# A change to a kernel

A Trainium2 kernel in raw Bass. Each change is traced through the code before it is run; then its result is given, and at the end why.

## The inputs

From the reference program:

~~~python
kernel_name = 'mk_gnn_resnorm_d2_gnn_r8_dfe0d1'
~~~

The reference program's inputs, by name, type and shape:

~~~text
x: float32 [12500, 64]
src: int32 [400000]
dst: int32 [400000]
edge_attr_32: float32 [400000, 32]
L0_gnn_u: float32 [16, 1]
L0_gnn_W1: float32 [97, 128]
L0_gnn_b1: float32 [128]
L0_gnn_W2: float32 [128, 64]
L0_gnn_b2: float32 [64]
L1_gnn_W1: float32 [64, 128]
L1_gnn_b1: float32 [128]
L1_gnn_W2: float32 [128, 64]
L1_gnn_b2: float32 [64]
~~~

## The kernel

This version passes the check below. Parts that the changes do not touch are left out, as marked.

~~~python
from contextlib import ExitStack
import concourse.bass as bass
from concourse import mybir
F32, BF16, I32 = mybir.dt.float32, mybir.dt.bfloat16, mybir.dt.int32
ALU = mybir.AluOpType
ACT = mybir.ActivationFunctionType
AX = mybir.AxisListType.X
P = 128
N, E = 12500, 400000
COLS = E // P
W = -(-N // P)
NPAD = W * P
LASTROWS = N - (W - 1) * P
D, A, HID = 64, 32, 128
ROW = A + 1
GT = 5
GROUPS = COLS // GT
SJ = 125
SCHUNKS = COLS // SJ
CJ = 25
CHUNKS = COLS // CJ
SW = 7
STEPS = W // SW
BIG = 3.4e38
EPS = 1e-5
assert E % P == 0 and GROUPS * GT == COLS and GROUPS % 2 and SCHUNKS % 2 and CHUNKS % 2 and STEPS * SW == W
def paired(eng, count, body):
    pairs = count // 2
    body(0, 0, 0)
    body(1, 1, 0)
    with eng.Fori(1, pairs) as i:
        body(i * 2, 0, i)
        body(i * 2 + 1, 1, i)
    if count % 2:
        body(count - 1, 0, pairs)
def build(nc, x, src, dst, attr, u, w1, b1, w2, b2, v1, c1, v2, c2, out):
    with ExitStack() as ctx:
        def sb(name, shape, dt=F32):
            return ctx.enter_context(nc.sbuf_tensor(name, shape, dt))
        def pair(name, shape, dt=F32):
            return [sb(f"{name}{h}", shape, dt) for h in range(2)]
        def sem(name):
            return ctx.enter_context(nc.semaphore(name))
        def dram(name, shape):
            return nc.dram_tensor(name, shape, F32, kind="Internal").ap()
# ... lines 46 to 49 left out
        def node_view(t):
            return t.rearrange("(w l) f -> l w f", l=P)
        def edge_view(t, first=0):
            return t[first:first + E, :].rearrange("(p j) f -> p (j f)", p=P)
        ps = ctx.enter_context(nc.psum_tensor("ps", [P, 8 * 512], F32))
        ps_src = ps[:, 0:W]
        ps_dst = ps[:, 512:512 + W]
        ps_small = [ps[:, 1024:1024 + W], ps[:, 1024 + P:1024 + P + W]]
        ps_lot = ps[:, 1024:1024 + GT * P // 2].bitcast(BF16)
        ps_same = ps[:, 1536:1536 + GT * P]
        ps_rank = [ps[:, 2560 + 512 * h:2560 + 512 * h + GT * W] for h in range(2)]
        HALF = SW * P // 2
        ps_cat = ps[:, 1536:1536 + SW * P]
        ps_hid = [ps[:, 2560 + 512 * h:2560 + 512 * h + HALF] for h in range(2)]
        ps_node = ps[:, 3584:3584 + SW * D]
        ps_turn = ps[:, 0:512]
        diff = sb("diff", [P, P], I32)
        col_i = sb("col_i", [P, P], I32)
        col = sb("col", [P, P], BF16)
        ident = sb("ident", [P, P])
        ident_b = sb("ident_b", [P, P], BF16)
        before = sb("before", [P, P])
# ... lines 72 to 81 left out
        part = [arena[:, (k + 1) * COLS:(k + 2) * COLS].bitcast(I32) for k in range(4)]
        INLEN = (SJ + 1) * ROW
        arena2 = sb("arena2", [P, 2 * INLEN])
        keys = arena2[:, 0:2 * COLS].bitcast(BF16).rearrange("p (j k) -> p j k", k=4)
        scan_in = [arena2[:, h * INLEN:(h + 1) * INLEN] for h in range(2)]
        got_rows = [arena2[:, h * CJ * D:(h + 1) * CJ * D].rearrange("p (j f) -> p j f", f=D) for h in range(2)]
        src_i = sb("src_i", [P, COLS], I32)
        cont = sb("cont", [P, COLS])
        stage = pair("stage", [P, GT, 4], BF16)
        stage_f = pair("stage_f", [P, GT, 4])
        lo = pair("lo", [P, GT, P], BF16)
        hi = pair("hi", [P, GT, W], BF16)
        dlo = pair("dlo", [P, GT, P], BF16)
        dhi = pair("dhi", [P, GT, W], BF16)
        lot_b = sb("lot_b", [P, GT * P], BF16)
        lot_f = sb("lot_f", [P, GT * P])
        same = sb("same", [P, GT, P], BF16)
        snap = pair("snap", [P, W])
        picked = sb("picked", [P, GT, W])
        rank = pair("rank", [P, GT], I32)
        attr_in = pair("attr_in", [P, GT, A])
        rows = pair("rows", [P, GT, ROW])
# ... lines 104 to 112 left out
        base = sb("base", [P, W])
# ... lines 114 to 119 left out
        xs = sb("xs", [P, W, D])
        corr = pair("corr", [P, SW, D])
        cat = pair("cat", [P, SW, 3 * A])
        cat_t = sb("cat_t", [3 * A, SW * P])
        hid = sb("hid", [P, SW * P])
        mid = sb("mid", [P, SW, D])
        sq = sb("sq", [P, SW, D])
        res = pair("res", [P, SW, D])
        stat = sb("stat", [P, 4, SW])
        whole = pair("whole", [P, 1])
        edge_key = [sb(f"edge_key{k}", [P, 3]) for k in range(2)]
# ... lines 131 to 148 left out
        s_src, s_dst, s_x, s_w, s_iota, s_const, s_init, s_keep = (sem(n) for n in (
            "s_src", "s_dst", "s_x", "s_w", "s_iota", "s_const", "s_init", "s_keep"))
        s_part, s_keys, s_xready, s_xpad = (sem(n) for n in ("s_part", "s_keys", "s_xready", "s_xpad"))
        a_zeroed, a_staged, a_onehot, a_used = (sem(n) for n in ("a_zeroed", "a_staged", "a_onehot", "a_used"))
        n_cnt, n_sums, n_chain, n_seed, n_deg, n_root = (sem(n) for n in (
            "n_cnt", "n_sums", "n_chain", "n_seed", "n_deg", "n_root"))
        b_staged, b_onehot, b_used, b_turned, b_copied, b_same, b_masked = (sem(n) for n in (
            "b_staged", "b_onehot", "b_used", "b_turned", "b_copied", "b_same", "b_masked"))
        b_snap, b_state, b_ranked, b_picked, b_pos, b_rows, b_seen = (sem(n) for n in (
            "b_snap", "b_state", "b_ranked", "b_picked", "b_pos", "b_rows", "b_seen"))
        b_attr = [sem(f"b_attr{h}") for h in range(2)]
        b_scat = [[sem(f"b_scat{h}_{k}") for k in range(GT)] for h in range(2)]
        c_in = [sem(f"c_in{h}") for h in range(2)]
# ... lines 162 to 171 left out
        m_link, m_cat, m_turned, m_copied, m_hid, m_relu, m_node, m_chain, m_var, m_root, m_done = (
            sem(n) for n in ("m_link", "m_cat", "m_turned", "m_copied", "m_hid", "m_relu", "m_node",
                             "m_chain", "m_var", "m_root", "m_done"))
# ... lines 175 to 178 left out
        SRC_GROUPS = [313, 312]
        G_HALF = [CHUNKS - CHUNKS // 2, CHUNKS // 2]
        C_HALF = [SCHUNKS - SCHUNKS // 2, SCHUNKS // 2]
        LINKS = COLS - 1
        assert SRC_GROUPS[0] == GROUPS - GROUPS // 2
        INIT = 16 * (3 * STEPS + 3 + 2)
        WLOAD = 16 * 10
        def at_end(g, count):
            return isinstance(g, int) and g == count - 1
        def at_start(g):
            return isinstance(g, int) and g < 2
        @block.sync
        def _(sp):
            sp.dma_start(src_i[:, :], src.rearrange("(p j) -> p j", p=P)).then_inc(s_src, 16)
            sp.dma_start(dst_i, dst.rearrange("(p j) -> p j", p=P)).then_inc(s_dst, 16)
            sp.wait_ge(s_xpad, 1)
            dst_rows = dst.rearrange("(p j a) -> p j a", p=P, a=1)
            sp.dma_start(dst_side[1:P, 0:1], dst_rows[0:P - 1, COLS - 1, :]).then_inc(s_dst, 16)
            sp.dma_start(dst_side[0:P - 1, 1:2], dst_rows[1:P, 0, :]).then_inc(s_dst, 16)
            sp.dma_start(xs[:, 0:W - 1, :],
# ... lines 199 to 217 left out
            def attributes(g, h, i):
                if not at_start(g):
                    sp.wait_ge(b_rows, g - 1)
                sp.dma_start(attr_in[h].rearrange("p t a -> p (t a)"),
                             edge_view(attr)[:, bass.ds(g * (GT * A), GT * A)]).then_inc(b_attr[h], 16)
            paired(sp, GROUPS, attributes)
            for h in range(2):
                for k in range(GT):
                    sp.wait_ge(b_scat[h][k], 16 * SRC_GROUPS[h])
            sp.wait_ge(s_init, INIT)
            sp.dma_start(edge_key[0][:, 2:3], by_src[2:E + 2, :].rearrange("(p j) f -> p j f", p=P)[
                :, COLS - 1, A:A + 1]).then_inc(c_next, 16)
            def scan_load(g, h, i):
                if not at_start(g):
                    sp.wait_ge(c_scan, g - 1)
                sp.dma_start(scan_in[h][:, 0:ROW],
                             edge_view(by_src)[:, bass.ds(g * (SJ * ROW), ROW)]).then_inc(c_in[h], 16)
                sp.dma_start(scan_in[h][:, ROW:INLEN],
                             edge_view(by_src, 1)[:, bass.ds(g * (SJ * ROW), SJ * ROW)]).then_inc(c_in[h], 16)
            paired(sp, SCHUNKS, scan_load)
            def step_load(mode):
                def load(g, h, i):
                    if mode or not at_start(g):
                        sp.wait_ge(m_cat, mode * STEPS + g - 1)
                    sp.dma_start(corr[h][:, :, :],
                                 node_view(correction[mode])[:, bass.ds(g * SW, SW), :]).then_inc(m_corr[h], 16)
                return load
            def step_store(mode):
                def store(g, h, i):
                    sp.wait_ge(m_done, mode * STEPS + g + 1)
                    if mode < 2:
                        sp.dma_start(node_view(table[mode])[:, bass.ds(g * SW, SW), :],
                                     ys[:, bass.ds(g * SW, SW), :]).then_inc(m_store[h], 16)
                    elif at_end(g, STEPS):
                        sp.dma_start(out[g * SW * P:(W - 1) * P, :].rearrange("(w l) f -> l w f", l=P),
                                     res[h][:, 0:SW - 1, :]).then_inc(m_store[h], 16)
                        sp.dma_start(out[(W - 1) * P:N, :], res[h][0:LASTROWS, SW - 1, :]).then_inc(m_store[h], 16)
                    else:
                        sp.dma_start(out[0:(W - 1) * P, :].rearrange("(w l) f -> l w f", l=P)[
                            :, bass.ds(g * SW, SW), :], res[h][:, :, :]).then_inc(m_store[h], 16)
                return store
            def node_io(mode):
                sp.wait_ge(k_scat, 16 * (mode + 1))
                load, store = step_load(mode), step_store(mode)
                load(0, 0, 0)
                def body(g, h, i):
                    load(g + 1, 1 - h, 0)
                    store(g, h, i)
                paired(sp, STEPS - 1, body)
                store(STEPS - 1, 1, 0)
            node_io(0)
            for q in range(2):
                def rows_out(g, h, i):
                    sp.wait_ge(g_chain, g * CJ + (q * LINKS + CJ - 1))
                    sp.dma_start(edge_view(running[q + 1])[:, bass.ds(g * (CJ * D), CJ * D)],
                                 got_rows[h].rearrange("p j f -> p (j f)")).then_inc(g_out[h], 16)
# ... lines 274 to 277 left out
        @block.gpsimd
        def _(pool):
            nc.gpsimd.iota(diff[:, :], [[1, P]], base=0, channel_multiplier=-1).then_inc(s_iota, 1)
            nc.gpsimd.iota(col_i[:, :], [[1, P]], base=0, channel_multiplier=0).then_inc(s_iota, 1)
            def scatter(g, h, i):
                pool.wait_ge(b_pos, g + 1)
                pool.sem_inc(b_seen, 1)
                pool.wait_ge(b_rows, g + 1)
                pool.sem_inc(b_seen, 1)
                for k in range(GT):
                    nc.gpsimd.indirect_dma_start(
                        out=by_src, out_offset=bass.IndirectOffsetOnAxis(ap=rank[h][:, k:k + 1], axis=0),
                        in_=rows[h][:, k, :], in_offset=None).then_inc(b_scat[h][k], 16)
            pool.wait_ge(s_init, INIT)
            paired(pool, GROUPS, scatter)
            def aggregate(mode):
                pool.wait_ge(k_chain, 8 * mode + 8)
                nc.gpsimd.indirect_dma_start(
                    out=correction[mode],
                    out_offset=bass.IndirectOffsetOnAxis(ap=target[min(mode, 1)][:, 0:1], axis=0),
                    in_=carry[:, :], in_offset=None, bounds_check=NPAD - 1,
                    oob_is_err=False).then_inc(k_scat, 16)
                for h in range(2):
                    if mode == 0:
                        pool.wait_ge(c_out[h], 16 * C_HALF[h])
                    else:
                        pool.wait_ge(g_out[h], 16 * mode * G_HALF[h])
                if mode == 0:
                    pool.wait_ge(n_deg, 1)
                for w in range(W):
                    h, k, turn = w // SW % 2, w % SW, mode * STEPS // 2 + w // (2 * SW)
                    if turn:
                        pool.wait_ge(m_got[h][k], 16 * turn)
                    nc.gpsimd.indirect_dma_start(
                        out=agg[:, w, :], out_offset=None, in_=running[mode],
                        in_offset=bass.IndirectOffsetOnAxis(ap=end_row[min(mode, 1)][:, w:w + 1], axis=0),
                    ).then_inc(m_got[h][k], 16)
            aggregate(0)
            for q in range(2):
                for h in range(2):
                    pool.wait_ge(m_store[h], 16 * (q + 1) * (STEPS // 2))
                def gather(g, h, i):
                    pool.wait_ge(g_staged, g + (q * CHUNKS + 1))
                    pool.sem_inc(g_seen, 1)
                    if not at_start(g):
                        pool.wait_ge(g_out[h], i * 16 + 16 * q * G_HALF[h])
                        pool.sem_inc(g_seen, 1)
                        pool.wait_ge(g_chain, g * CJ + (q * LINKS - CJ))
                        pool.sem_inc(g_seen, 1)
                    for k in range(CJ):
                        nc.gpsimd.indirect_dma_start(
                            out=got_rows[h][:, k, :], out_offset=None, in_=table[q],
                            in_offset=bass.IndirectOffsetOnAxis(ap=gidx[h][:, k:k + 1], axis=0),
                            ).then_inc(g_got[h][k], 16)
                paired(pool, CHUNKS, gather)
                aggregate(q + 1)
        @block.scalar
        def _(act):
            def to_keys(k):
                act.wait_ge(s_part, k + 1)
                nc.scalar.copy(keys[:, :, k], part[k]).then_inc(s_keys, 1)
            to_keys(0)
            to_keys(1)
            to_keys(2)
            to_keys(3)
            def group(g, h, i):
                act.wait_ge(b_turned, g + 1)
                if not isinstance(g, int) or g > 0:
                    act.wait_ge(b_ranked, g)
                nc.scalar.copy(lot_b[:, :], ps_lot)
                nc.scalar.copy(lot_f[:, :], ps_lot).then_inc(b_copied, 1)
                act.wait_ge(b_attr[h], i * 16 + 16)
                if not at_start(g):
                    for k in range(GT):
                        act.wait_ge(b_scat[h][k], i * 16)
                nc.scalar.copy(rows[h][:, :, 0:A], attr_in[h][:, :, :])
                nc.scalar.copy(rows[h][:, :, A], src_i[:, bass.ds(g * GT, GT)]).then_inc(b_rows, 1)
                for t in range(GT):
                    act.wait_ge(b_state, g * GT + (t + 1))
                    nc.scalar.copy(snap[(t + h) % 2][:, :], ps_src).then_inc(b_snap, 1)
            paired(act, GROUPS, group)
            act.wait_ge(n_deg, 1)
            nc.scalar.activation(root[:, :], last[:, :], ACT.Sqrt).then_inc(n_root, 1)
            def scan_store(g, h, i):
                act.wait_ge(c_scan, g + 1)
                act.dma_start(edge_view(running[0])[:, bass.ds(g * (SJ * D), SJ * D)],
                              scan_out[h].rearrange("p j f -> p (j f)")).then_inc(c_out[h], 16)
            paired(act, SCHUNKS, scan_store)
            def node_step(mode):
                F = D if mode else 3 * A
                bias = bcol[:, 3:4] if mode else bias0[:, 0:1]
                def step(g, h, i):
                    if mode < 2:
                        act.wait_ge(m_turned, g + (mode * STEPS + 1))
                        nc.scalar.copy(cat_t[0:F, :], ps_cat[0:F, :]).then_inc(m_copied, 1)
                        act.wait_ge(m_hid, g + (mode * STEPS + 1))
                        for e in range(2):
                            last_one = nc.scalar.activation(hid[:, e * HALF:(e + 1) * HALF], ps_hid[e],
                                                            ACT.Relu, bias=bias)
                        last_one.then_inc(m_relu, 1)
                    if mode != 1:
                        act.wait_ge(m_var, g + (mode // 2 * STEPS + 1))
                        nc.scalar.activation(stat[:, 2, :], stat[:, 1, :], ACT.Sqrt).then_inc(m_root, 1)
                paired(act, STEPS, step)
            node_step(0)
            for q in range(2):
                def stage_idx(g, h, i):
                    if q or not at_start(g):
                        act.wait_ge(g_chain, g * CJ + (q * LINKS - CJ - 1))
                    nc.scalar.copy(gidx[h][:, :], src_i[:, bass.ds(g * CJ, CJ)]).then_inc(g_staged, 1)
                paired(act, CHUNKS, stage_idx)
                node_step(q + 1)
        @block.tensor
        def _(pe):
            pe.wait_ge(s_const, 1)
            nc.tensor.matmul(ps_src, zeros_b[:, :], zeros_b[:, 0:W], start=True, stop=False,
                             skip_group_check=True)
            nc.tensor.matmul(ps_dst, zeros_b[:, :], zeros_b[:, 0:W], start=True, stop=False,
                             skip_group_check=True)
            def count(g, h, i):
                pe.wait_ge(a_onehot, g + 1)
                for t in range(GT):
                    mm = nc.tensor.matmul(ps_src, lo[h][:, t, :], hi[h][:, t, :], start=False, stop=False,
                                          skip_group_check=True)
                mm.then_inc(a_used, 1)
            paired(pe, GROUPS, count)
            def prefix(k):
                pe.wait_ge(n_cnt, k + 1)
                nc.tensor.matmul(ps_small[0], before[:, :], cnt[k][:, :], start=True, stop=True)
                nc.tensor.matmul(ps_small[1], ones[:, :], cnt[k][:, :], start=True,
                                 stop=True).then_inc(n_sums, 1)
            prefix(0)
            pe.wait_ge(n_seed, 1)
            nc.tensor.matmul(ps_src, ident[:, :], base[:, :], start=True, stop=False,
                             skip_group_check=True).then_inc(b_state, 1)
            def group(g, h, i):
                pe.wait_ge(b_onehot, g + 1)
                if not isinstance(g, int) or g > 0:
                    pe.wait_ge(b_copied, g)
                for t in range(GT):
                    mm = nc.tensor.transpose(ps_lot[:, t * P:(t + 1) * P], lo[h][:, t, :], ident_b[:, :])
                mm.then_inc(b_turned, 1)
                for t in range(GT):
                    nc.tensor.matmul(ps_dst, dlo[h][:, t, :], dhi[h][:, t, :], start=False, stop=False,
                                     skip_group_check=True)
                pe.wait_ge(b_copied, g + 1)
                for t in range(GT):
                    one = lot_b[:, t * P:(t + 1) * P]
                    mm = nc.tensor.matmul(ps_same[:, t * P:(t + 1) * P], one, one, start=True, stop=True)
                mm.then_inc(b_same, 1)
                for t in range(GT):
                    pe.wait_ge(b_snap, g * GT + (t + 1))
                    nc.tensor.matmul(ps_rank[h][:, t * W:(t + 1) * W], lot_f[:, t * P:(t + 1) * P],
                                     snap[(t + h) % 2][:, :], start=(t == 0), stop=False,
                                     skip_group_check=True)
                    nc.tensor.matmul(ps_src, lo[h][:, t, :], hi[h][:, t, :], start=False, stop=False,
                                     skip_group_check=True).then_inc(b_state, 1)
                pe.wait_ge(b_masked, g + 1)
                for t in range(GT):
                    mm = nc.tensor.matmul(ps_rank[h][:, t * W:(t + 1) * W], same[:, t, :], hi[h][:, t, :],
                                          start=False, stop=(t == GT - 1), skip_group_check=True)
                mm.then_inc(b_ranked, 1)
            paired(pe, GROUPS, group)
            prefix(1)
            def turn(mode):
                pe.wait_ge(k_chain, 8 * mode + 2)
                tail = scan_out[0][:, SJ - 1, :] if mode == 0 else got_rows[0][:, CJ - 1, :]
                nc.tensor.transpose(ps_turn[0:D, 0:P], whole_w[:, :], ident[:, :])
                nc.tensor.transpose(ps_turn[0:D, P:2 * P], tail, ident[:, :]).then_inc(k_turned, 1)
                pe.wait_ge(k_chain, 8 * mode + 7)
                nc.tensor.transpose(ps_turn[:, 2 * P:2 * P + D], carry_t[:, 0:P], ident[0:D, 0:D]
                                    ).then_inc(k_back, 1)
            def node_step(mode):
                F, wa, wb = (D, v1_s, v2_s) if mode else (3 * A, w1_s, w2_s)
                def step(g, h, i):
                    k = g + (mode * STEPS + 1)
                    pe.wait_ge(m_cat, k)
                    for t in range(SW):
                        mm = nc.tensor.transpose(ps_cat[0:3 * A, t * P:(t + 1) * P], cat[h][:, t, :], ident[:, :])
                    mm.then_inc(m_turned, 1)
                    pe.wait_ge(m_copied, k)
                    for e in range(2):
                        mm = nc.tensor.matmul(ps_hid[e], wa[:, :], cat_t[0:F, e * HALF:(e + 1) * HALF],
                                              start=True, stop=True)
                    mm.then_inc(m_hid, 1)
                    pe.wait_ge(m_relu, k)
                    if mode or not (isinstance(g, int) and g == 0):
                        pe.wait_ge(m_done, g + mode * STEPS)
                    for t in range(SW):
                        mm = nc.tensor.matmul(ps_node[:, t * D:(t + 1) * D], hid[:, t * P:(t + 1) * P],
                                              wb[:, :], start=True, stop=True)
                    mm.then_inc(m_node, 1)
                paired(pe, STEPS, step)
            pe.wait_ge(s_w, WLOAD)
            for mode in range(3):
                turn(mode)
# ... lines 474 to 476 left out
        def _(dve):
            V = nc.vector
            V.memset(xs[:, W - 1, :], 0.0)
            V.memset(dst_side[:, :], -1).then_inc(s_xpad, 1)
            V.memset(ones[:, :], 1.0)
            V.memset(zeros_b[:, :], 0.0)
            V.memset(nothing[0][:, :, 0:A], 0.0)
            V.memset(nothing[0][:, :, A:D], -BIG)
            V.memset(nothing[1][:, :, :], 0.0)
            V.memset(carry_t[:, 0:1], 0.0)
            V.memset(sentinel[:, :], -1.0).then_inc(s_keep, 1)
            dve.wait_ge(s_iota, 2)
            for t in (ident, ident_b):
                V.tensor_scalar(t[:, :], diff[:, :], 0.0, None, ALU.is_equal)
            for t in (before, before_b):
                V.tensor_scalar(t[:, :], diff[:, :], 0.0, None, ALU.is_gt)
            V.tensor_copy(col[:, :], col_i[:, :]).then_inc(s_const, 1)
            dve.wait_ge(s_const, 1)
            dve.wait_ge(s_src, 16)
            V.tensor_scalar(part[0], src_i[:, :], P - 1, None, ALU.bitwise_and).then_inc(s_part, 1)
            V.tensor_scalar(part[1], src_i[:, :], 7, None, ALU.logical_shift_right).then_inc(s_part, 1)
            dve.wait_ge(s_dst, 48)
            V.tensor_scalar(part[2], dst_i, P - 1, None, ALU.bitwise_and).then_inc(s_part, 1)
            V.tensor_scalar(part[3], dst_i, 7, None, ALU.logical_shift_right).then_inc(s_part, 1)
            V.tensor_copy(edge_key[1][:, 0:1], dst_i[:, 0:1])
            V.tensor_copy(edge_key[1][:, 1:2], dst_i[:, COLS - 1:COLS])
            V.tensor_copy(edge_key[1][:, 2:3], dst_side[:, 1:2])
            V.tensor_tensor(cont[:, 0:1], dst_i[:, 0:1], dst_side[:, 0:1], ALU.is_equal)
            V.tensor_tensor(cont[:, 1:COLS], dst_i[:, 1:COLS], dst_i[:, 0:COLS - 1],
                            ALU.is_equal).then_inc(s_const, 1)
            dve.wait_ge(s_keys, 4)
            def onehots(g, h, staged, outs, used):
                if not at_start(g):
                    dve.wait_ge(used, g - 1)
                V.tensor_copy(stage_f[h][:, :, :], keys[:, bass.ds(g * GT, GT), :]).then_inc(staged, 1)
                dve.wait_ge(staged, g + 1)
                for k, o, n in outs:
                    for t in range(GT):
                        op = V.tensor_scalar(o[h][:, t, :], col[:, 0:n], stage_f[h][:, t, k:k + 1], None,
                                             ALU.is_equal)
                return op
            def count(g, h, i):
                onehots(g, h, a_staged, ((0, lo, P), (1, hi, W)), a_used).then_inc(a_onehot, 1)
            paired(dve, GROUPS, count)
            chain = [0]
            def link(op):
                chain[0] += 1
                op.then_inc(n_chain, 1)
                dve.wait_ge(n_chain, chain[0])
            def prefix(k, counts):
                V.tensor_copy(cnt[k][:, :], counts).then_inc(n_cnt, 1)
                dve.wait_ge(n_cnt, k + 1)
                dve.wait_ge(n_sums, k + 1)
                link(V.tensor_copy(total[:, :], ps_small[1]))
                link(V.tensor_tensor_scan(incl[:, :], ones[:, 0:W], total[:, :], 0.0, ALU.mult, ALU.add))
                link(V.tensor_tensor(incl[:, :], incl[:, :], total[:, :], ALU.subtract))
                link(V.tensor_tensor(base[:, :], incl[:, :], ps_small[0], ALU.add))
                link(V.tensor_scalar(has[:, :], cnt[k][:, :], 0.0, None, ALU.is_gt))
                link(V.tensor_tensor(last[:, :], base[:, :], cnt[k][:, :], ALU.add))
                link(V.scalar_tensor_tensor(last[:, :], last[:, :], float(-1 - E), has[:, :], ALU.add, ALU.mult))
                link(V.tensor_scalar(end_row[k][:, :], last[:, :], float(E), None, ALU.add))
            dve.wait_ge(a_used, GROUPS)
            prefix(0, ps_src)
            V.tensor_scalar(base[:, :], base[:, :], 1.0, None, ALU.add).then_inc(n_seed, 1)
            link(V.tensor_scalar(inv_cnt[:, :], cnt[0][:, :], 1.0, None, ALU.max))
            link(V.reciprocal(inv_cnt[:, :], inv_cnt[:, :]))
            def rank_onehots(g, h):
                onehots(g, h, b_staged, ((0, lo, P), (1, hi, W), (2, dlo, P), (3, dhi, W)),
                        b_picked).then_inc(b_onehot, 1)
            def place(g, h, i):
                if not at_end(g, GROUPS):
                    rank_onehots(g + 1, 1 - h)
                dve.wait_ge(b_same, g + 1)
                V.tensor_tensor(same[:, :, :], ps_same.rearrange("p (t e) -> p t e", e=P),
                                before_b[:, :].unsqueeze(1).to_broadcast([P, GT, P]),
                                ALU.mult).then_inc(b_masked, 1)
                dve.wait_ge(b_ranked, g + 1)
                V.tensor_tensor(picked[:, :, :], ps_rank[h].rearrange("p (t w) -> p t w", w=W),
                                hi[h][:, :, :], ALU.mult).then_inc(b_picked, 1)
                dve.wait_ge(b_picked, g + 1)
                dve.wait_ge(b_rows, g + 1)
                V.tensor_reduce(rank[h][:, :], picked[:, :, :], AX, ALU.add).then_inc(b_pos, 1)
            rank_onehots(0, 0)
            paired(dve, GROUPS, place)
            dve.wait_ge(b_ranked, GROUPS)
            prefix(1, ps_dst)
            V.tensor_scalar(last[:, :], cnt[1][:, :], 1.0, None, ALU.add).then_inc(n_deg, 1)
            dve.wait_ge(n_root, 1)
            link(V.reciprocal(dis[:, :], root[:, :]))
# ... lines 566 to 571 left out
            def scan(g, h, i):
# ... lines 573 to 575 left out
                e = scan_in[h].rearrange("p (j f) -> p j f", f=ROW)
                V.tensor_tensor(flag[:, :], e[:, 1:SJ + 1, A], e[:, 0:SJ, A], ALU.is_equal).then_inc(c_flag, 1)
                dve.wait_ge(c_flag, g * 3 + 1)
                V.tensor_reduce(whole_c[:, bass.ds(g, 1)], flag[:, :], AX, ALU.min)
                V.tensor_scalar(sign[:, :], flag[:, :], 2.0, -1.0, ALU.mult, ALU.add).then_inc(c_flag, 1)
                if isinstance(g, int) and g == 0:
                    V.tensor_copy(first_cont[0][:, :], flag[:, 0:1])
# ... lines 583 to 585 left out
                dve.wait_ge(c_flag, g * 3 + 2)
                V.tensor_scalar(limit[:, :], sign[:, :], BIG, None, ALU.mult).then_inc(c_flag, 1)
                dve.wait_ge(c_flag, g * 3 + 3)
                if not at_start(g):
# ... lines 590 to 598 left out
            def carries(mode):
                base_k, step = 8 * mode, [0]
                k = min(mode, 1)
                def klink(op):
                    step[0] += 1
                    op.then_inc(k_chain, 1)
                    dve.wait_ge(k_chain, base_k + step[0])
                if mode == 0:
                    dve.wait_ge(c_scan, SCHUNKS)
                    klink(V.tensor_reduce(whole[0][:, :], whole_c[:, :], AX, ALU.min))
                    dve.wait_ge(c_next, 16)
# ... lines 610 to 617 left out
                S = A if mode == 0 else D
# ... lines 619 to 637 left out
            def node_stage(mode):
                def window(t, g):
                    return t[:, bass.ds(g * SW, SW), :]
                def wide(t, g, n):
                    return t[:, bass.ds(g * SW, SW)].unsqueeze(2).to_broadcast([P, SW, n])
                def features(g, h, i):
                    step = [0]
                    def mlink(op):
                        step[0] += 1
                        op.then_inc(m_link, 1)
                        dve.wait_ge(m_link, g * 2 + (2 * mode * STEPS + step[0]))
# ... lines 649 to 652 left out
                    if mode == 0:
                        mlink(V.tensor_tensor(c[:, :, 0:A], window(agg, g)[:, :, 0:A], corr[h][:, :, 0:A], ALU.add))
                        mlink(V.tensor_tensor(c[:, :, A:D], window(agg, g)[:, :, A:D], corr[h][:, :, A:D], ALU.max))
                        V.tensor_tensor(c[:, :, D:3 * A], c[:, :, 0:A], wide(inv_cnt, g, A),
                                        ALU.mult).then_inc(m_cat, 1)
                    else:
                        dve.wait_ge(m_cat, g + mode * STEPS)
                        mlink(V.tensor_tensor(sq[:, :, :], window(agg, g), corr[h][:, :, :], ALU.add))
                        mlink(V.tensor_tensor(sq[:, :, :], sq[:, :, :], window(ys, g), ALU.add))
                        V.tensor_tensor(c[:, :, 0:D], sq[:, :, :], wide(dis, g, D), ALU.mult).then_inc(m_cat, 1)
                def result(g, h, i):
                    if mode == 1:
                        dve.wait_ge(m_node, g + (STEPS + 1))
                        V.tensor_tensor(window(ys, g), ps_node.rearrange("p (t f) -> p t f", f=D),
                                        wide(dis, g, D), ALU.mult).then_inc(m_done, 1)
                        return
                    step = [0]
                    first = 0 if mode == 0 else 7 * STEPS
                    def clink(op):
                        step[0] += 1
                        op.then_inc(m_chain, 1)
                        dve.wait_ge(m_chain, g * 7 + (first + step[0]))
                    def spread(k):
                        return stat[:, k, :].unsqueeze(2).to_broadcast([P, SW, D])
# ... lines 677 to 704 left out
                def body(g, h, i):
                    features(g + 1, 1 - h, i + h)
                    result(g, h, i)
# ... lines 708 to 729 left out
_INS = ["x", "src", "dst", "edge_attr_32", "L0_gnn_u", "L0_gnn_W1", "L0_gnn_b1", "L0_gnn_W2", "L0_gnn_b2",
        "L1_gnn_W1", "L1_gnn_b1", "L1_gnn_W2", "L1_gnn_b2"]
def kernel(**inputs):
# ... lines 733 to 737 left out
    for name in _INS:
        a = np.ascontiguousarray(inputs[name])
        arrays[f"in_{name}"] = a
        args.append(nc.dram_tensor(f"in_{name}", a.shape, mybir.dt.from_np(a.dtype), kind="ExternalInput").ap())
    result = nc.dram_tensor("result", (N, D), F32, kind="ExternalOutput").ap()
# ... lines 743 to 746 left out
~~~

## The check

Each version is built for the chip and then run in the instruction-level simulator with its race detector on. The run must end, and the outputs must be finite and agree with the reference within bounds. A version can fail by a data race, a semaphore race, a deadlock, NaN or inf, wrong values, a read of memory that it has not written, or a refusal by the build. The simulator fills memory that was never written with NaN and refuses most reads of bytes that still belong to an earlier tile.

## Change 1, to the kernel above

~~~diff
--- before.py
+++ after.py
@@ -15,6 +15,8 @@
 ROW = A + 1
 GT = 5
 GROUPS = COLS // GT
+UT = 2 * GT
+UNITS = -(-COLS // UT)
 SJ = 125
 SCHUNKS = COLS // SJ
 CJ = 25
@@ -23,7 +25,7 @@
 STEPS = W // SW
 BIG = 3.4e38
 EPS = 1e-5
-assert E % P == 0 and GROUPS * GT == COLS and GROUPS % 2 and SCHUNKS % 2 and CHUNKS % 2 and STEPS * SW == W
+assert E % P == 0 and GROUPS * GT == COLS and GROUPS % 2 and UNITS % 2 and SCHUNKS % 2 and CHUNKS % 2 and STEPS * SW == W
 def paired(eng, count, body):
     pairs = count // 2
     body(0, 0, 0)
@@ -64,8 +66,7 @@
         ps_node = ps[:, 3584:3584 + SW * D]
         ps_turn = ps[:, 0:512]
         diff = sb("diff", [P, P], I32)
-        col_i = sb("col_i", [P, P], I32)
-        col = sb("col", [P, P], BF16)
+        col = sb("col", [P, P, UT], BF16)
         ident = sb("ident", [P, P])
         ident_b = sb("ident_b", [P, P], BF16)
         before = sb("before", [P, P])
@@ -82,20 +83,20 @@
         part = [arena[:, (k + 1) * COLS:(k + 2) * COLS].bitcast(I32) for k in range(4)]
         INLEN = (SJ + 1) * ROW
         arena2 = sb("arena2", [P, 2 * INLEN])
-        keys = arena2[:, 0:2 * COLS].bitcast(BF16).rearrange("p (j k) -> p j k", k=4)
+        KP = UNITS * UT
+        keys = arena2[:, 0:2 * KP].bitcast(BF16).rearrange("p (k j) -> p k j", k=4)
+        col_i = arena2[:, 2 * KP:2 * KP + P * UT].bitcast(I32)
         scan_in = [arena2[:, h * INLEN:(h + 1) * INLEN] for h in range(2)]
         got_rows = [arena2[:, h * CJ * D:(h + 1) * CJ * D].rearrange("p (j f) -> p j f", f=D) for h in range(2)]
         src_i = sb("src_i", [P, COLS], I32)
         cont = sb("cont", [P, COLS])
-        stage = pair("stage", [P, GT, 4], BF16)
-        stage_f = pair("stage_f", [P, GT, 4])
-        lo = pair("lo", [P, GT, P], BF16)
-        hi = pair("hi", [P, GT, W], BF16)
-        dlo = pair("dlo", [P, GT, P], BF16)
-        dhi = pair("dhi", [P, GT, W], BF16)
-        lot_b = sb("lot_b", [P, GT * P], BF16)
-        lot_f = sb("lot_f", [P, GT * P])
-        same = sb("same", [P, GT, P], BF16)
+        lo = pair("lo", [P, P, UT], BF16)
+        hi = pair("hi", [P, W, UT], BF16)
+        dlo = pair("dlo", [P, P, UT], BF16)
+        dhi = pair("dhi", [P, W, UT], BF16)
+        lot_b = pair("lot_b", [P, GT * P], BF16)
+        lot_f = pair("lot_f", [P, GT * P])
+        same = pair("same", [P, GT, P], BF16)
         snap = pair("snap", [P, W])
         picked = sb("picked", [P, GT, W])
         rank = pair("rank", [P, GT], I32)
@@ -120,11 +121,11 @@
         xs = sb("xs", [P, W, D])
         corr = pair("corr", [P, SW, D])
         cat = pair("cat", [P, SW, 3 * A])
-        cat_t = sb("cat_t", [3 * A, SW * P])
-        hid = sb("hid", [P, SW * P])
-        mid = sb("mid", [P, SW, D])
-        sq = sb("sq", [P, SW, D])
-        res = pair("res", [P, SW, D])
+        NODE = 2 * CJ * D
+        cat_t = arena2[0:3 * A, NODE:NODE + SW * P]
+        hid = arena2[:, NODE + SW * P:NODE + 2 * SW * P]
+        mid, sq, *res = (arena2[:, NODE + 2 * SW * P + k * SW * D:NODE + 2 * SW * P + (k + 1) * SW * D]
+                         .rearrange("p (w f) -> p w f", f=D) for k in range(4))
         stat = sb("stat", [P, 4, SW])
         whole = pair("whole", [P, 1])
         edge_key = [sb(f"edge_key{k}", [P, 3]) for k in range(2)]
@@ -149,13 +150,13 @@
         s_src, s_dst, s_x, s_w, s_iota, s_const, s_init, s_keep = (sem(n) for n in (
             "s_src", "s_dst", "s_x", "s_w", "s_iota", "s_const", "s_init", "s_keep"))
         s_part, s_keys, s_xready, s_xpad = (sem(n) for n in ("s_part", "s_keys", "s_xready", "s_xpad"))
-        a_zeroed, a_staged, a_onehot, a_used = (sem(n) for n in ("a_zeroed", "a_staged", "a_onehot", "a_used"))
+        a_onehot, a_used = (sem(n) for n in ("a_onehot", "a_used"))
         n_cnt, n_sums, n_chain, n_seed, n_deg, n_root = (sem(n) for n in (
             "n_cnt", "n_sums", "n_chain", "n_seed", "n_deg", "n_root"))
-        b_staged, b_onehot, b_used, b_turned, b_copied, b_same, b_masked = (sem(n) for n in (
-            "b_staged", "b_onehot", "b_used", "b_turned", "b_copied", "b_same", "b_masked"))
-        b_snap, b_state, b_ranked, b_picked, b_pos, b_rows, b_seen = (sem(n) for n in (
-            "b_snap", "b_state", "b_ranked", "b_picked", "b_pos", "b_rows", "b_seen"))
+        b_onehot, b_turned, b_copied, b_same, b_masked = (sem(n) for n in (
+            "b_onehot", "b_turned", "b_copied", "b_same", "b_masked"))
+        b_snap, b_state, b_looked, b_ranked, b_picked, b_pos, b_rows, b_seen = (sem(n) for n in (
+            "b_snap", "b_state", "b_looked", "b_ranked", "b_picked", "b_pos", "b_rows", "b_seen"))
         b_attr = [sem(f"b_attr{h}") for h in range(2)]
         b_scat = [[sem(f"b_scat{h}_{k}") for k in range(GT)] for h in range(2)]
         c_in = [sem(f"c_in{h}") for h in range(2)]
@@ -278,7 +279,7 @@
         @block.gpsimd
         def _(pool):
             nc.gpsimd.iota(diff[:, :], [[1, P]], base=0, channel_multiplier=-1).then_inc(s_iota, 1)
-            nc.gpsimd.iota(col_i[:, :], [[1, P]], base=0, channel_multiplier=0).then_inc(s_iota, 1)
+            nc.gpsimd.iota(col_i, [[1, P], [0, UT]], base=0, channel_multiplier=0).then_inc(s_iota, 1)
             def scatter(g, h, i):
                 pool.wait_ge(b_pos, g + 1)
                 pool.sem_inc(b_seen, 1)
@@ -335,27 +336,36 @@
         def _(act):
             def to_keys(k):
                 act.wait_ge(s_part, k + 1)
-                nc.scalar.copy(keys[:, :, k], part[k]).then_inc(s_keys, 1)
+                nc.scalar.copy(keys[:, k, 0:COLS], part[k]).then_inc(s_keys, 1)
             to_keys(0)
             to_keys(1)
             to_keys(2)
             to_keys(3)
-            def group(g, h, i):
+            def copy_turned(g, h):
                 act.wait_ge(b_turned, g + 1)
-                if not isinstance(g, int) or g > 0:
-                    act.wait_ge(b_ranked, g)
-                nc.scalar.copy(lot_b[:, :], ps_lot)
-                nc.scalar.copy(lot_f[:, :], ps_lot).then_inc(b_copied, 1)
-                act.wait_ge(b_attr[h], i * 16 + 16)
-                if not at_start(g):
-                    for k in range(GT):
-                        act.wait_ge(b_scat[h][k], i * 16)
-                nc.scalar.copy(rows[h][:, :, 0:A], attr_in[h][:, :, :])
-                nc.scalar.copy(rows[h][:, :, A], src_i[:, bass.ds(g * GT, GT)]).then_inc(b_rows, 1)
-                for t in range(GT):
-                    act.wait_ge(b_state, g * GT + (t + 1))
-                    nc.scalar.copy(snap[(t + h) % 2][:, :], ps_src).then_inc(b_snap, 1)
-            paired(act, GROUPS, group)
+                nc.scalar.copy(lot_b[h][:, :], ps_lot)
+                nc.scalar.copy(lot_f[h][:, :], ps_lot).then_inc(b_copied, 1)
+            def snapshot(g, h, t):
+                act.wait_ge(b_state, g * GT + (t + 1))
+                if not (isinstance(g, int) and g * GT + t < 2):
+                    act.wait_ge(b_looked, g * GT + (t - 1))
+                nc.scalar.copy(snap[(h * GT + t) % 2][:, :], ps_src).then_inc(b_snap, 1)
+            def unit(v, b, i):
+                for h in range(1 if at_end(v, UNITS) else 2):
+                    g = v * 2 + h
+                    for t in range(GT):
+                        snapshot(g, h, t)
+                        if t == 0:
+                            act.wait_ge(b_attr[h], v * 16 + 16)
+                            if not (isinstance(v, int) and v == 0):
+                                for k in range(GT):
+                                    act.wait_ge(b_scat[h][k], v * 16)
+                            nc.scalar.copy(rows[h][:, :, 0:A], attr_in[h][:, :, :])
+                            nc.scalar.copy(rows[h][:, :, A], src_i[:, bass.ds(g * GT, GT)]).then_inc(b_rows, 1)
+                        if t == 1 and not at_end(v, UNITS):
+                            copy_turned(g + 1, 1 - h)
+            copy_turned(0, 0)
+            paired(act, UNITS, unit)
             act.wait_ge(n_deg, 1)
             nc.scalar.activation(root[:, :], last[:, :], ACT.Sqrt).then_inc(n_root, 1)
             def scan_store(g, h, i):
@@ -369,7 +379,7 @@
                 def step(g, h, i):
                     if mode < 2:
                         act.wait_ge(m_turned, g + (mode * STEPS + 1))
-                        nc.scalar.copy(cat_t[0:F, :], ps_cat[0:F, :]).then_inc(m_copied, 1)
+                        nc.scalar.copy(cat_t[0:F], ps_cat[0:F, :]).then_inc(m_copied, 1)
                         act.wait_ge(m_hid, g + (mode * STEPS + 1))
                         for e in range(2):
                             last_one = nc.scalar.activation(hid[:, e * HALF:(e + 1) * HALF], ps_hid[e],
@@ -396,11 +406,11 @@
                              skip_group_check=True)
             def count(g, h, i):
                 pe.wait_ge(a_onehot, g + 1)
-                for t in range(GT):
-                    mm = nc.tensor.matmul(ps_src, lo[h][:, t, :], hi[h][:, t, :], start=False, stop=False,
+                for t in range(UT if not at_end(g, UNITS) else COLS % UT):
+                    mm = nc.tensor.matmul(ps_src, lo[h][:, :, t], hi[h][:, :, t], start=False, stop=False,
                                           skip_group_check=True)
                 mm.then_inc(a_used, 1)
-            paired(pe, GROUPS, count)
+            paired(pe, UNITS, count)
             def prefix(k):
                 pe.wait_ge(n_cnt, k + 1)
                 nc.tensor.matmul(ps_small[0], before[:, :], cnt[k][:, :], start=True, stop=True)
@@ -410,34 +420,54 @@
             pe.wait_ge(n_seed, 1)
             nc.tensor.matmul(ps_src, ident[:, :], base[:, :], start=True, stop=False,
                              skip_group_check=True).then_inc(b_state, 1)
-            def group(g, h, i):
-                pe.wait_ge(b_onehot, g + 1)
-                if not isinstance(g, int) or g > 0:
+            def turn_tiles(b, n, g, h, first):
+                if not first:
                     pe.wait_ge(b_copied, g)
                 for t in range(GT):
-                    mm = nc.tensor.transpose(ps_lot[:, t * P:(t + 1) * P], lo[h][:, t, :], ident_b[:, :])
+                    mm = nc.tensor.transpose(ps_lot[:, t * P:(t + 1) * P], lo[b][:, :, h * GT + t],
+                                             ident_b[:, :])
                 mm.then_inc(b_turned, 1)
+            def pair_up(g, h, first):
+                pe.wait_ge(b_copied, g + 1)
+                if not first:
+                    pe.wait_ge(b_masked, g)
                 for t in range(GT):
-                    nc.tensor.matmul(ps_dst, dlo[h][:, t, :], dhi[h][:, t, :], start=False, stop=False,
-                                     skip_group_check=True)
-                pe.wait_ge(b_copied, g + 1)
-                for t in range(GT):
-                    one = lot_b[:, t * P:(t + 1) * P]
+                    one = lot_b[h][:, t * P:(t + 1) * P]
                     mm = nc.tensor.matmul(ps_same[:, t * P:(t + 1) * P], one, one, start=True, stop=True)
                 mm.then_inc(b_same, 1)
-                for t in range(GT):
-                    pe.wait_ge(b_snap, g * GT + (t + 1))
-                    nc.tensor.matmul(ps_rank[h][:, t * W:(t + 1) * W], lot_f[:, t * P:(t + 1) * P],
-                                     snap[(t + h) % 2][:, :], start=(t == 0), stop=False,
-                                     skip_group_check=True)
-                    nc.tensor.matmul(ps_src, lo[h][:, t, :], hi[h][:, t, :], start=False, stop=False,
-                                     skip_group_check=True).then_inc(b_state, 1)
-                pe.wait_ge(b_masked, g + 1)
-                for t in range(GT):
-                    mm = nc.tensor.matmul(ps_rank[h][:, t * W:(t + 1) * W], same[:, t, :], hi[h][:, t, :],
-                                          start=False, stop=(t == GT - 1), skip_group_check=True)
-                mm.then_inc(b_ranked, 1)
-            paired(pe, GROUPS, group)
+            def look_up(b, g, h, t):
+                k = h * GT + t
+                pe.wait_ge(b_snap, g * GT + (t + 1))
+                nc.tensor.matmul(ps_src, lo[b][:, :, k], hi[b][:, :, k], start=False, stop=False,
+                                 skip_group_check=True).then_inc(b_state, 1)
+                mm = nc.tensor.matmul(ps_rank[h][:, t * W:(t + 1) * W], lot_f[h][:, t * P:(t + 1) * P],
+                                      snap[k % 2][:, :], start=(t == 0), stop=False, skip_group_check=True)
+                mm.then_inc(b_looked, 1)
+            def unit(v, b, i):
+                for h in range(1 if at_end(v, UNITS) else 2):
+                    g = v * 2 + h
+                    more = not (at_end(v, UNITS))
+                    if more:
+                        if h == 1:
+                            pe.wait_ge(b_onehot, v + 2)
+                        turn_tiles(b if h == 0 else 1 - b, v, g + 1, 1 - h, False)
+                    for t in range(GT):
+                        if more and t == GT - 1:
+                            pair_up(g + 1, 1 - h, False)
+                        look_up(b, g, h, t)
+                    for t in range(GT):
+                        nc.tensor.matmul(ps_dst, dlo[b][:, :, h * GT + t], dhi[b][:, :, h * GT + t],
+                                         start=False, stop=False, skip_group_check=True)
+                    pe.wait_ge(b_masked, g + 1)
+                    for t in range(GT):
+                        mm = nc.tensor.matmul(ps_rank[h][:, t * W:(t + 1) * W], same[h][:, t, :],
+                                              hi[b][:, :, h * GT + t], start=False, stop=(t == GT - 1),
+                                              skip_group_check=True)
+                    mm.then_inc(b_ranked, 1)
+            pe.wait_ge(b_onehot, 1)
+            turn_tiles(0, 0, 0, 0, True)
+            pair_up(0, 0, True)
+            paired(pe, UNITS, unit)
             prefix(1)
             def turn(mode):
                 pe.wait_ge(k_chain, 8 * mode + 2)
@@ -490,7 +520,7 @@
                 V.tensor_scalar(t[:, :], diff[:, :], 0.0, None, ALU.is_equal)
             for t in (before, before_b):
                 V.tensor_scalar(t[:, :], diff[:, :], 0.0, None, ALU.is_gt)
-            V.tensor_copy(col[:, :], col_i[:, :]).then_inc(s_const, 1)
+            V.tensor_copy(col[:, :, :].rearrange("p w t -> p (w t)"), col_i).then_inc(s_const, 1)
             dve.wait_ge(s_const, 1)
             dve.wait_ge(s_src, 16)
             V.tensor_scalar(part[0], src_i[:, :], P - 1, None, ALU.bitwise_and).then_inc(s_part, 1)
@@ -505,19 +535,18 @@
             V.tensor_tensor(cont[:, 1:COLS], dst_i[:, 1:COLS], dst_i[:, 0:COLS - 1],
                             ALU.is_equal).then_inc(s_const, 1)
             dve.wait_ge(s_keys, 4)
-            def onehots(g, h, staged, outs, used):
-                if not at_start(g):
-                    dve.wait_ge(used, g - 1)
-                V.tensor_copy(stage_f[h][:, :, :], keys[:, bass.ds(g * GT, GT), :]).then_inc(staged, 1)
-                dve.wait_ge(staged, g + 1)
+            def onehots(v, b, outs):
                 for k, o, n in outs:
-                    for t in range(GT):
-                        op = V.tensor_scalar(o[h][:, t, :], col[:, 0:n], stage_f[h][:, t, k:k + 1], None,
-                                             ALU.is_equal)
+                    m = COLS % UT if at_end(v, UNITS) else UT
+                    op = V.tensor_tensor(o[b][:, :, 0:m], col[:, 0:n, 0:m],
+                                         keys[:, k, bass.ds(v * UT, m)].unsqueeze(1).to_broadcast([P, n, m]),
+                                         ALU.is_equal)
                 return op
-            def count(g, h, i):
-                onehots(g, h, a_staged, ((0, lo, P), (1, hi, W)), a_used).then_inc(a_onehot, 1)
-            paired(dve, GROUPS, count)
+            def count(v, b, i):
+                if not at_start(v):
+                    dve.wait_ge(a_used, v - 1)
+                onehots(v, b, ((0, lo, P), (1, hi, W))).then_inc(a_onehot, 1)
+            paired(dve, UNITS, count)
             chain = [0]
             def link(op):
                 chain[0] += 1
@@ -535,29 +564,35 @@
                 link(V.tensor_tensor(last[:, :], base[:, :], cnt[k][:, :], ALU.add))
                 link(V.scalar_tensor_tensor(last[:, :], last[:, :], float(-1 - E), has[:, :], ALU.add, ALU.mult))
                 link(V.tensor_scalar(end_row[k][:, :], last[:, :], float(E), None, ALU.add))
-            dve.wait_ge(a_used, GROUPS)
+            dve.wait_ge(a_used, UNITS)
             prefix(0, ps_src)
             V.tensor_scalar(base[:, :], base[:, :], 1.0, None, ALU.add).then_inc(n_seed, 1)
             link(V.tensor_scalar(inv_cnt[:, :], cnt[0][:, :], 1.0, None, ALU.max))
             link(V.reciprocal(inv_cnt[:, :], inv_cnt[:, :]))
-            def rank_onehots(g, h):
-                onehots(g, h, b_staged, ((0, lo, P), (1, hi, W), (2, dlo, P), (3, dhi, W)),
-                        b_picked).then_inc(b_onehot, 1)
-            def place(g, h, i):
-                if not at_end(g, GROUPS):
-                    rank_onehots(g + 1, 1 - h)
+            def rank_onehots(v, b):
+                if not at_start(v):
+                    dve.wait_ge(b_picked, v * 2 - 2)
+                onehots(v, b, ((0, lo, P), (1, hi, W), (2, dlo, P), (3, dhi, W))).then_inc(b_onehot, 1)
+            def place(b, g, h):
                 dve.wait_ge(b_same, g + 1)
-                V.tensor_tensor(same[:, :, :], ps_same.rearrange("p (t e) -> p t e", e=P),
+                V.tensor_tensor(same[h][:, :, :], ps_same.rearrange("p (t e) -> p t e", e=P),
                                 before_b[:, :].unsqueeze(1).to_broadcast([P, GT, P]),
                                 ALU.mult).then_inc(b_masked, 1)
                 dve.wait_ge(b_ranked, g + 1)
                 V.tensor_tensor(picked[:, :, :], ps_rank[h].rearrange("p (t w) -> p t w", w=W),
-                                hi[h][:, :, :], ALU.mult).then_inc(b_picked, 1)
+                                hi[b][:, :, h * GT:(h + 1) * GT].rearrange("p w t -> p t w"),
+                                ALU.mult).then_inc(b_picked, 1)
                 dve.wait_ge(b_picked, g + 1)
                 dve.wait_ge(b_rows, g + 1)
                 V.tensor_reduce(rank[h][:, :], picked[:, :, :], AX, ALU.add).then_inc(b_pos, 1)
+            def unit(v, b, i):
+                if not at_end(v, UNITS):
+                    rank_onehots(v + 1, 1 - b)
+                place(b, v * 2, 0)
+                if not at_end(v, UNITS):
+                    place(b, v * 2 + 1, 1)
             rank_onehots(0, 0)
-            paired(dve, GROUPS, place)
+            paired(dve, UNITS, unit)
             dve.wait_ge(b_ranked, GROUPS)
             prefix(1, ps_dst)
             V.tensor_scalar(last[:, :], cnt[1][:, :], 1.0, None, ALU.add).then_inc(n_deg, 1)
~~~

### Trace

1. The hunks, in order.
- Constants: `UT = 10`, `UNITS = 313` (`COLS = 3125`), and the assert asks for `UNITS` odd.
- `col` becomes `[P, P, UT]`.
- `keys` becomes `p k j` with `KP = 3130`; `col_i` moves into `arena2`; `lo`, `hi`, `dlo`, `dhi` put the tile index last, 10 wide; `lot_b`, `lot_f`, `same` become pairs; `stage`, `stage_f` go.
- `cat_t`, `hid`, `mid`, `sq`, `res` become views of `arena2`.
- Semaphores: `a_zeroed`, `a_staged`, `b_staged`, `b_used` go, `b_looked` is added.
- Pool: the iota fills `col_i` with `[[1, P], [0, UT]]`.
- ScalarE: `to_keys` writes `keys[:, k, 0:COLS]`; `group` becomes `copy_turned`, `snapshot`, `unit`.
- ScalarE: `cat_t[0:F]`.
- TensorE `count` runs over units.
- TensorE `group` becomes `turn_tiles`, `pair_up`, `look_up`, `unit` (banks 0 to 6).
- VectorE: the `col` copy is flattened.
- VectorE: `onehots` becomes one broadcast `tensor_tensor` per key.
- VectorE: `rank_onehots`, `place`, `unit`; `a_used` is awaited to `UNITS`.

2. Layout of `arena2`. It holds 2·126·33 = 8316 floats. `keys` takes 0..6260, which is 12520 bf16 = 4·3130. `col_i` takes 6260..7540, disjoint from `keys` and inside the tensor. `NODE = 3200`: `cat_t` 3200..4096, `hid` 4096..4992, `mid`, `sq`, `res` 4992..6784. These lie above `got_rows` (0..3200) but over both `scan_in` halves. Is the scan over before they are written? `step_load` follows `sp.wait_ge(k_scat, ...)`, the `k_scat` DMA follows `k_chain`, and `carries(0)` begins with `dve.wait_ge(c_scan, SCHUNKS)`; `m_cat` and so `cat_t` come behind that chain. Parts of `scan`, `features` and `result` are left out. SBUF grows by about 1.4 KiB net; the total cannot be formed.

3. `col` and operands. The iota gives value w at position w·10+t; VectorE copies it after `dve.wait_ge(s_iota, 2)` and waits `s_const` 1 before use. The new `tensor_tensor` has two SBUF inputs both starting at partition 0. The transposes read `lo` with step 10 but still write `ps_lot` with unit step and runs of 128, the aligned form that the Trainium skill, PSUM — Partial Sum Buffer, gives as landing at its own addresses. The `picked` product has one PSUM input.

4. The count phase. `paired` with 313 gives `pairs = 156`: bodies 0, 1, then the loop up to v = 311, then the integer 312. Trip 2 waits `a_used >= 1` before rewriting slot 0, which unit 0 used. At v = 312 `at_end` is true, `m = 3125 % 10 = 5`, and the read is `keys[:, k, 3120:3125]`, all written. TensorE uses 5 tiles there, `a_used` ends at 313, and `dve.wait_ge(a_used, UNITS)` matches.

5. Can the rank pipeline deadlock? Prologue: `b_onehot` 1, `b_turned` 1, `b_copied` 1, `b_same` 1. Group 0: TensorE turns group 1 (`b_copied >= 1`), `b_turned` 2. ScalarE takes snapshot 0 on the seed's `b_state` 1, snapshot 1 on `b_state` 2, then `copy_turned(1, 1)` gives `b_copied` 2. At t = 4 `pair_up(1)` needs `b_copied >= 2` and `b_masked >= 1`; VectorE masks group 0 after two onehot rounds that wait on nothing. Group 1 needs `b_onehot >= 2`, already given. For a middle v, `rank_onehots(v+1)` waits `b_picked >= 2v`, met by its own `place(2v-1)`. The last unit runs h = 0 only, g = 624, on all three engines, and `b_ranked` reaches 625. No cycle appears.

6. The removed `act.wait_ge(b_ranked, g)`. It guarded `lot_b` and `lot_f`. Now `copy_turned(g+1)` writes slot 1−h, last read by `look_up` of g−1 and by the earlier `pair_up(g-1)`. It stands behind `snapshot(g, h, 1)`, which waits `b_looked >= 5g`, the last look-up of g−1. The Trainium skill, TensorE: Matmul & The Clock Gate, states that matmuls end in program order, so the `pair_up` reads are covered as well.

7. `snap` and bank 0. Snapshot n writes slot n % 2 (5h+t has the parity of 5g+t) after `b_looked >= n-1`, so look-up n−2 has finished with that slot. The `ps_src` matmul of tile n follows `b_snap >= n+1`, and snapshot n+1 follows `b_state >= n+2`, so the two engines alternate on bank 0. Swapping the two matmuls changes no value, since the look-up reads `snap`.

8. Other banks. `ps_lot` (bank 2): `turn_tiles(g+1)` waits `b_copied >= g+1`. `ps_same` (banks 3, 4): `pair_up(g+1)` waits `b_masked >= g+1`, the read of group g. `ps_rank[h]` (banks 5, 6): group g's first write follows `pair_up(g)`, which waited `b_masked >= g`; that mask is issued after `dve.wait_ge(b_picked, g-1)` in `place(g-2)`. `same[h]` is rewritten after `place(g-1)` waited `b_ranked >= g`, past its reader g−2. Each bank has its closing wait.

9. Onehot slots, `rows`, `rank`. `lo[1-b]` is rewritten after `b_picked >= 2v`, which follows `b_ranked >= 2v`, the last TensorE use by unit v−1. At h = 0 the turn reads `lo[b]` columns 5..9, at h = 1 `lo[1-b]` columns 0..4, as group g+1 needs. Group 2v+h is trip v of half h, so `b_attr[h] >= 16v+16` and `b_scat[h][k] >= 16v` agree with the unchanged SP and Pool loops, and `rank[h]` stays behind `b_rows`.

10. The last onehot round of the rank phase. Who writes `keys[:, k, 3125:3130]`? `to_keys` writes `0:COLS` only, `col_i` starts past the end of `keys`, and no printed memset touches `arena2`. Does anything read the pad? `unit` calls `rank_onehots(v + 1, 1 - b)`. Unit 312's onehots are therefore built from v = 311, which is `body(i * 2 + 1, 1, i)` inside `Fori` at i = 155. There `v + 1` is a register expression, and `at_end` requires `isinstance(g, int)`, so it is false and `m = UT`. The read is `keys[:, k, bass.ds(3120, 10)]` for all four k, which includes five unwritten columns per key on every partition. The integer call v = 312 skips `rank_onehots`, so the `m = 5` form is never taken in this phase. The compare would give finite results, and TensorE and `place` use only columns 0..4 of those tiles, so the outputs would not change; the fault is the read itself.

11. Weighing. Steps 4 to 9 close the order, bank and deadlock questions with printed waits. Step 10 is a read of never-written SBUF that occurs on every schedule, near the end of the rank phase and before the node views of step 2 are used. A build refusal of the new iota or broadcast forms is a smaller possibility that no printed line establishes. The forecast is that the run stops at VectorE's read of `keys` columns 3125..3129 at v = 311; a pass would need that read to go unreported, since the values are unused.

Verdict before the run: it reads memory that it has not written, or goes out of bounds (chance of passing: 20 in 100).

### Result

The version read memory that it had not written, or went out of bounds.

~~~text
RuntimeError: Attempt to read data for sbuf tensor arena2 (id: 18) accessed memory that's partially uninitialized
~~~

## Trying a fix

Step 10 found this: `arena2` in the message holds `keys`, whose columns 3125 to 3129 per key nobody writes, while `unit` at v = 311 reads them. The pad must be defined on VectorE before `s_part` lets ScalarE write beside it.

~~~diff
--- before.py
+++ after.py
@@ -509,4 +509,5 @@
             V.memset(xs[:, W - 1, :], 0.0)
             V.memset(dst_side[:, :], -1).then_inc(s_xpad, 1)
+            V.memset(keys[:, :, COLS:KP], 0.0)
             V.memset(ones[:, :], 1.0)
             V.memset(zeros_b[:, :], 0.0)
~~~

The memset defines all 4·5 pad elements of each partition. VectorE's later wait on `s_const` orders it before the onehot reads, and `s_part` puts ScalarE's writes after it. The last pad ends at float 6260, where `col_i` starts. Tile columns 5 to 9 of unit 312 stay unused, so values do not change. No space or semaphore count is added. The remaining risk is a fault later in the scan or node stages that this read hid. Chance of passing: 79 in 100.

The patched version passed the check.

The run confirms that defining the pad ends the refusal and leaves the outputs within bounds; the patched version was not run on a chip. The memset defines the bytes whose read the check refuses. By the code no output uses those values, so the outputs would be the same without it, and the patch only quiets the check. "Must be defined on VectorE before `s_part`" is too strong: the pad shares no byte with `keys[:, k, 0:COLS]`, so an ordered write before v = 311 would do. The guard for `m` stays ineffective there.

## Why change 1 failed

The deciding rule is the simulator's refusal of a VectorE read of bytes never written, used or not; that a version can fail by such a read comes from the check's text, that use does not matter from the result. Before the change `keys` had exactly `COLS` columns and groups of `GT` divided them, so no pad existed. By the code only the checker objects, since the pad's onehots reach no output (not run on a chip).

The trace in hindsight. Step 10 decided it, by asking who writes the pad and which calls of `onehots` meet the guard as an integer. Step 2's ordering of the node views behind the scan rested partly on left-out lines of `scan`, `features` and `result`, and its space total was not formed. The results settle two doubts of step 11: the build accepted the new iota and broadcast forms, and the read was reported although its values are unused. The patched version leaves the waits of steps 5 to 9 and the overlay of step 2 untouched, so the simulator found no second fault there; that says nothing about the chip.

To carry over. When a buffer is padded up to a whole number of units, find who writes the pad, and check each tail guard that tests `isinstance(g, int)` at every call site: a look-ahead call with `v + 1` reaches the last unit from inside `Fori`, where the guard is false.
